# A change to a kernel

A Trainium2 kernel in raw Bass. Each change is traced through the code before it is run; then its result is given, and at the end why.

## The inputs

From the reference program:

~~~python
kernel_name = 'mk_hybrid_d1_jaxref_r8_9d83a1'
~~~

The reference program's inputs, by name, type and shape:

~~~text
L0_attn_a_x: float32 [8, 256, 128]
L0_attn_a_Wq: float32 [128, 128]
L0_attn_a_Wk: float32 [128, 128]
L0_attn_a_Wv: float32 [128, 128]
L0_attn_a_Wo: float32 [128, 128]
L0_attn_a_W_down_kv: float32 [128, 32]
L0_attn_a_W_up_k: float32 [32, 128]
L0_attn_a_W_up_v: float32 [32, 128]
L0_attn_b_in_proj_w: float32 [512, 128]
L0_attn_b_conv_w: float32 [256, 1, 4]
L0_attn_b_conv_b: float32 [256]
L0_attn_b_x_proj_w: float32 [96, 256]
L0_attn_b_dt_proj_w: float32 [256, 64]
L0_attn_b_dt_proj_b: float32 [256]
L0_attn_b_A_log: float32 [256, 16]
L0_attn_b_D: float32 [256]
L0_attn_b_out_proj_w: float32 [128, 256]
L0_attn_b_ffn_w1: float32 [512, 128]
L0_attn_b_ffn_b1: float32 [512]
L0_attn_b_ffn_w2: float32 [128, 512]
L0_attn_b_ffn_b2: float32 [128]
L0_ffn_gate_w: float32 [8, 128]
L0_ffn_gate_b: float32 [8]
L0_ffn_w1: float32 [8, 512, 128]
L0_ffn_b1: float32 [8, 512]
L0_ffn_w2: float32 [8, 128, 512]
L0_ffn_b2: float32 [8, 128]
~~~

## The kernel

This version passes the check below. Parts that the changes do not touch are left out, as marked.

~~~python
from contextlib import ExitStack
import concourse.bass as bass
from concourse import mybir
F32 = mybir.dt.float32
BF16 = mybir.dt.bfloat16
U32 = mybir.dt.uint32
BF16_ONE = 0x3F80
ALU = mybir.AluOpType
ACT = mybir.ActivationFunctionType
AX = mybir.AxisListType
P = 128
B, S = 8, 256
NTOK = B * S
NT = NTOK // P
QT = S // P
HEADS, HD = 16, 8
GROUPS, GH = 4, 4
CLAMP = 10000.0
EPS = 1e-5
BANK = 512
E_N, HID = 8, 512
HC = HID // P
SLOT_TILES = 24
DI, NS, DTR = 256, 16, 64
DC = DI // P
class Program:
# ... lines 27 to 36 left out
    def semaphores(self, prefix, names):
        return [self.sem(f"{prefix}_{n}") for n in names.split()]
def buffers(nc, stack, prefix):
    def sb(name, shape, dtype=F32):
        return stack.enter_context(nc.sbuf_tensor(f"{prefix}_{name}", shape, dtype))
# ... lines 42 to 44 left out
def load_phase(prog, d):
    nc = prog.nc
    (loaded, zeroed, scratch_cleared) = prog.semaphores("ld", "loaded zeroed scratch_cleared")
    with nc.Block() as block:
        @block.sync
        def _(sp):
            for q in range(4):
                tiles = slice(q * 4, q * 4 + 4)
                sp.dma_start(prog.x[:, tiles, :], d["x"].rearrange("(t p) c -> p t c", p=P)[:, tiles, :]).then_inc(loaded, 16)
            sp.dma_start(prog.ident[:, :], d["c_ident"]).then_inc(loaded, 16)
            sp.dma_start(prog.route_consts[:, :], d["c_route"]).then_inc(loaded, 16)
            sp.dma_start(prog.tri[:, :], d["c_tri"].bitcast(BF16)).then_inc(loaded, 16)
            sp.wait_ge(loaded, 16 * 7)
        @block.gpsimd
        def _(pool):
            pool.memset(prog.zeros[:, :], 0.0).then_inc(zeroed, 1)
            pool.memset(prog.ones_b[:, :], 1.0).then_inc(zeroed, 1)
            pool.memset(prog.inv_p[:, :], 1.0 / P).then_inc(zeroed, 1)
        @block.scalar
        def _(act):
            act.wait_ge(zeroed, 3)
            for q in range(0, SLOT_TILES, 4):
                act.dma_start(d["sorted_x"].rearrange("(j p) c -> p j c", p=P)[:, q:q + 4, :],
                              prog.zeros[:, :].rearrange("p (j c) -> p j c", j=4)).then_inc(scratch_cleared, 16)
            act.wait_ge(scratch_cleared, 16 * (SLOT_TILES // 4))
def norm_phase(prog, tag):
    nc = prog.nc
    x, xn, xnT = prog.x, prog.xn, prog.xnT
    (stats_done, moments_done, std_done, rstd_step, normed, transposed, evac_a, evac_v) = prog.semaphores(
        tag, "stats_done moments_done std_done rstd_step normed transposed evac_a evac_v")
    with ExitStack() as stack:
        sb, bank = buffers(nc, stack, tag)
# ... lines 77 to 84 left out
        block = stack.enter_context(nc.Block())
        @block.vector
        def _(dve):
# ... lines 88 to 97 left out
            dve.tensor_tensor(r2[:, :], r[:, :], r[:, :], ALU.mult).then_inc(rstd_step, 1)
            dve.wait_ge(rstd_step, 2)
            dve.tensor_tensor(r3[:, :], r2[:, :], var[:, :], ALU.mult).then_inc(rstd_step, 1)
            dve.wait_ge(rstd_step, 3)
            dve.tensor_scalar(r2[:, :], r3[:, :], -0.5, 1.5, ALU.mult, ALU.add).then_inc(rstd_step, 1)
            dve.wait_ge(rstd_step, 4)
            dve.tensor_tensor(r3[:, :], r2[:, :], r[:, :], ALU.mult).then_inc(rstd_step, 1)
            dve.wait_ge(rstd_step, 5)
            for t in range(NT):
                dve.tensor_scalar(xn[:, t, :], x[:, t, :], mom[:, t, 0:1], r3[:, t:t + 1],
                                  ALU.subtract, ALU.mult).then_inc(normed, 1)
            for q in (1, 3):
                dve.wait_ge(transposed, 4 * (q + 1))
                dve.tensor_copy(xnT[:, q * BANK:(q + 1) * BANK], tb[q][:, :]).then_inc(evac_v, 1)
        @block.tensor
        def _(pe):
            for t in range(NT):
                pe.wait_ge(normed, t + 1)
                pe.transpose(tb[t // 4][:, (t % 4) * P:(t % 4 + 1) * P], xn[:, t, :], prog.ident[:, :]).then_inc(transposed, 1)
        @block.scalar
        def _(act):
            act.wait_ge(moments_done, NT + 1)
            act.activation(std[:, :], var[:, :], ACT.Sqrt).then_inc(std_done, 1)
            for q in (0, 2):
                act.wait_ge(transposed, 4 * (q + 1))
                act.activation(xnT[:, q * BANK:(q + 1) * BANK], tb[q][:, :], ACT.Copy).then_inc(evac_a, 1)
def wait(engine, semaphore, value):
    if not isinstance(value, int) or value > 0:
        engine.wait_ge(semaphore, value)
def attention_phase(prog, d):
    nc = prog.nc
# ... lines 129 to 134 stand in the diff
        wkvT = sb("wkvT", [P, P])
        wvT = sb("wvT", [P, P])
        wdown = sb("wdown", [P, 32])
# ... lines 138 to 153 stand in the diff
        pr = [sb(f"pr{i}", [P, BANK]) for i in range(4)]
        prT = [sb(f"prT{i}", [P, BANK]) for i in range(8)]
        oT = sb("oT", [P, S])
        rden = sb("rden", [P, QT, GH])
        on = sb("on", [P, QT, P])
        onT = sb("onT", [P, S])
        score_b = [bank(f"score{i}") for i in range(2)]
        trans_b = [bank(f"trans{i}") for i in range(2)]
        out_b = [bank(f"out{i}") for i in range(2)]
# ... lines 163 to 198 stand in the diff
                pe.matmul(misc_b[0:32, 0:P], wdown[:, :], wkvT[:, :], start=True, stop=True).then_inc(eff_step, 1)
                pe.wait_ge(eff_evac, 1)
                pe.matmul(quad_b[:, 0:2 * P], downT[:, :], wup[:, :, :].rearrange("p a c -> p (a c)"),
                          start=True, stop=True).then_inc(eff_step, 1)
                pe.wait_ge(eff_evac, 2)
                for f in range(FILLS):
                    if f >= 4:
                        pe.wait_ge(evac_v if f % 2 else evac_a, (f - 4) // 2 + 1)
                    if f < 8:
                        w = wkv_eff[:, 0, :] if f % 2 else wq[:, :]
                        pe.matmul(proj_b[f % 4][:, :], w, xnT[:, (f // 2) * BANK:(f // 2 + 1) * BANK],
                                  start=True, stop=True).then_inc(projected_in, 1)
                    else:
                        for t in range(4):
                            tok = ((f - 8) * 4 + t) * P
                            last = pe.matmul(proj_b[f % 4][:, t * P:(t + 1) * P], xnT[:, tok:tok + P], wkv_eff[:, 1, :],
                                             start=True, stop=True)
                        last.then_inc(projected_in, 1)
            @block.scalar
            def _(act):
# ... lines 219 to 250 stand in the diff
                        wait(pe, exped, (b * H + n + 1) * QT)
                        wait(pe, pt_ready, b * H + n - 1)
                        for k in range(QT):
                            for q in range(QT):
                                last = pe.transpose(trans_b[n % 2][:, k * S + q * P:k * S + (q + 1) * P],
                                                    pr[n % 4][:, q * S + k * P:q * S + (k + 1) * P], ident[:, :])
                        last.then_inc(ptrans, 1)
                    g, at = (s - 7) // GH, (s - 7) % GH == 0
                    if at and live(g):
                        wait(pe, pt_ready, b * H + (g + 1) * GH)
                        wait(pe, vaug_ready, b * GROUPS + g + 1)
                        wait(pe, ot_ready, b * GROUPS + g - 1)
                        for k in range(QT):
                            for j in range(GH):
                                h = (g * GH + j) % H
                                last = pe.matmul(out_b[g % 2][32 * j:32 * j + 32, 0:S], vaug[:, k, h, :],
                                                 prT[h % 8][:, k * S:(k + 1) * S], start=(k == 0), stop=(k == QT - 1))
                        last.then_inc(attended, 1)
                    g, at = (s - 9) // GH, (s - 9) % GH == 0
                    if at and live(g):
                        wait(pe, ot_ready, b * GROUPS + g + 1)
                        wait(pe, normed, b * GROUPS + g)
                        for q in range(QT):
                            last = pe.transpose(quad_b[:, q * P:(q + 1) * P], oT[:, q * P:(q + 1) * P], ident[:, :])
                        last.then_inc(ot_trans, 1)
                    if s == 8 and live(-1):
                        wait(pe, normed, b * GROUPS)
                        for q in range(QT):
                            last = pe.transpose(misc_b[:, q * P:(q + 1) * P], on[:, q, :], ident[:, :])
                        last.then_inc(on_trans, 1)
                    if s == 10 and live(-1):
                        wait(pe, ont_ready, b)
                        for q in range(QT):
                            last = pe.matmul(misc_b[:, q * P:(q + 1) * P], onT[:, q * P:(q + 1) * P], wo[:, :],
                                             start=True, stop=True)
                        last.then_inc(projected, 1)
# ... lines 287 to 311 stand in the diff
                        if g >= 0:
                            wait(dve, on_trans, b)
                        heads = quad_b[:, 0:QT * P].rearrange("p (q j c) -> p q j c", q=QT, j=GH)
                        dve.reciprocal(rden[:, :, :], heads[:, :, :, HD]).then_inc(rden_ready, 1)
                        wait(dve, rden_ready, b * GROUPS + g + 1)
                        for q in range(QT):
                            last = dve.tensor_tensor(on[:, q, (g % GROUPS) * 32:(g % GROUPS + 1) * 32].rearrange("p (j c) -> p j c", j=GH),
                                                     heads[:, q, :, 0:HD],
                                                     rden[:, q, :].unsqueeze(2).to_broadcast([P, GH, HD]), ALU.mult)
                        last.then_inc(normed, 1)
                    if s == 11 and live(-1):
                        wait(dve, projected, b)
                        xs = x[:, bass.ds(b * QT - QT, QT), :]
                        dve.tensor_tensor(xs, misc_b[:, 0:QT * P].rearrange("p (q c) -> p q c", q=QT), xs, ALU.add).then_inc(added, 1)
            sequences(dve, steps)
# ... lines 327 to 345 stand in the diff
            sequence(0, True)
            with pool.Fori(1, B) as b:
# ... lines 348 to 354 stand in the diff
                        wait(act, negated, b * H + s + 1)
                        for q in range(QT):
                            act.activation(pr[s % 4][:, q * S:(q + 1) * S], sd[s % 4][:, q * S:(q + 1) * S], ACT.Exp,
                                           bias=negmax[:, s, q:q + 1]).then_inc(exped, 1)
                    n = s - 2
                    if live(n):
                        wait(act, ptrans, b * H + n + 1)
                        wait(act, attended, b * GROUPS + n // GH - 1)
                        act.activation(prT[n % 8][:, :], trans_b[n % 2][:, :], ACT.Copy).then_inc(pt_ready, 1)
                    g, at = (s - 7) // GH, (s - 7) % GH == 0
                    if at and live(g):
                        wait(act, attended, b * GROUPS + g + 1)
                        wait(act, ot_trans, b * GROUPS + g)
                        act.activation(oT[:, :], out_b[g % 2][:, 0:S], ACT.Copy).then_inc(ot_ready, 1)
                    if s == 9 and live(-1):
                        wait(act, on_trans, b)
                        act.activation(onT[:, :], misc_b[:, 0:S], ACT.Copy).then_inc(ont_ready, 1)
            sequences(act, steps)
R_LESS, R_THRESH, R_TILE, R_PART, R_ONES = 0, 8, 24, 48, 56
def experts_phase(prog, d, tag):
    nc = prog.nc
    x, xn, xnT, ident, rc = prog.x, prog.xn, prog.xnT, prog.ident, prog.route_consts
    U = 4
    WC = HID + HC * P + HC + 1
    with ExitStack() as stack:
        sb, bank = buffers(nc, stack, tag)
        gw = sb("gw", [P, E_N])
        gb = sb("gb", [P, E_N])
        logits = sb("logits", [P, NT, E_N])
        best = sb("best", [P, NT])
        work = sb("work", [P, NT, E_N])
        first = sb("first", [P, NT])
# ... lines 387 to 394 left out
        before = sb("before", [P, SLOT_TILES, E_N])
# ... lines 396 to 401 left out
        W = [sb(f"W{u}", [P, WC]) for u in range(U)]
# ... lines 403 to 405 left out
        (loaded, logits_done, onehot_done, counted, slots_done, owners_done, chain, scattered, sorted_loaded, transposed,
         evac_a, evac_v) = prog.semaphores(
            tag, "loaded logits_done onehot_done counted slots_done owners_done chain scattered sorted_loaded transposed evac_a evac_v")
        GROUPS_T = SLOT_TILES // 4
        with nc.Block() as block:
            @block.sync
            def _(sp):
                sp.dma_start(gw[:, :], d["gate_wT"]).then_inc(loaded, 16)
                sp.dma_start(gb[:, :], d["gate_b"].to_broadcast([P, E_N])).then_inc(loaded, 16)
                sp.wait_ge(scattered, 16 * NT)
                for q in range(GROUPS_T):
                    sp.dma_start(sorted_sb[:, q * 4:q * 4 + 4, :],
                                 d["sorted_x"].rearrange("(j p) c -> p j c", p=P)[:, q * 4:q * 4 + 4, :]).then_inc(sorted_loaded, 16)
            @block.tensor
            def _(pe):
                pe.wait_ge(loaded, 32)
                for t in range(NT):
                    last = pe.matmul(logit_b[:, t * E_N:(t + 1) * E_N], xnT[:, t * P:(t + 1) * P], gw[:, :], start=True, stop=True)
                last.then_inc(logits_done, 1)
# ... lines 425 to 429 left out
                for q in range(GROUPS_T):
                    if q >= 4:
                        pe.wait_ge(evac_v if q % 2 else evac_a, (q - 4) // 2 + 1)
                    for t in range(4):
                        last = pe.transpose(banks[q % 4][:, t * P:(t + 1) * P], sorted_sb[:, q * 4 + t, :], ident[:, :])
                    last.then_inc(transposed, 1)
            @block.vector
            def _(dve):
# ... lines 438 to 455 left out
                dve.tensor_tensor(onehot[:, :, :], less, over_e(first[:, :]), ALU.is_equal).then_inc(onehot_done, 1)
# ... lines 457 to 460 left out
                for e in range(E_N):
                    last = dve.tensor_tensor_scan(upto[:, e, :], rc[:, R_ONES:R_ONES + NT], total[:, :, e], 0.0, ALU.mult, ALU.add)
# ... lines 463 to 478 left out
                for q in range(1, GROUPS_T, 2):
                    dve.wait_ge(transposed, q + 1)
                    dve.tensor_copy(sortedT[:, q * BANK:(q + 1) * BANK], banks[q % 4][:, :]).then_inc(evac_v, 1)
            @block.gpsimd
            def _(pool):
                pool.wait_ge(slots_done, 1)
                for t in range(NT):
                    pool.indirect_dma_start(out=d["sorted_x"], out_offset=bass.IndirectOffsetOnAxis(ap=slot[:, t:t + 1], axis=0),
                                            in_=xn[:, t, :], in_offset=None).then_inc(scattered, 16)
            @block.scalar
            def _(act):
                for q in range(0, GROUPS_T, 2):
                    act.wait_ge(transposed, q + 1)
                    act.activation(sortedT[:, q * BANK:(q + 1) * BANK], banks[q % 4][:, :], ACT.Copy).then_inc(evac_a, 1)
# ... lines 493 to 497 left out
        with nc.Block() as block:
# ... lines 499 to 504 left out
            def _(sp):
                def fetch(i, u, first):
                    if not first:
                        sp.wait_ge(out_evac, i * U + (u - U + 1))
                    e = sp.value_load(owner[0:1, bass.ds(i * U + u, 1)], min_val=0, max_val=E_N - 1)
                    sp.dma_start(W[u][:, :], d["experts"][bass.ds(e * P, P), :]).then_inc(fetched[u], 16)
                sp.wait_ge(owners_done, 1)
                for u in range(U):
                    fetch(0, u, True)
                with sp.Fori(1, PASSES) as i:
                    for u in range(U):
                        fetch(i, u, False)
            @block.tensor
            def _(pe):
                def steps(i, numbers, live):
                    for s in numbers:
                        if live(s):
# ... lines 522 to 524 left out
                            for c in range(HC):
                                last = pe.matmul(banks[(s % 2) * 2 + c // 2][:, (c % 2) * P:(c % 2 + 1) * P],
# ... lines 527 to 530 left out
                        if live(n):
# ... lines 532 to 535 left out
                            for c in range(HC):
                                last = pe.matmul(banks[4 + u % 2][:, 0:P], W[u][:, HID + c * P:HID + (c + 1) * P], hT[u][:, c, :],
# ... lines 538 to 541 left out
            def _(act):
                def steps(i, numbers, live):
                    for s in numbers:
                        if live(s):
                            wait(act, out_done, i * U + s - U + 1)
                            wait(act, hidden_done, i * U + s + 1)
                            for c in (0, 1):
                                last = act.activation(hT[s][:, c, :], banks[(s % 2) * 2][:, c * P:(c + 1) * P], ACT.Relu,
# ... lines 550 to 558 left out
            def _(dve):
                def steps(i, numbers, live):
                    for s in numbers:
                        if live(s):
                            wait(dve, out_done, i * U + s - U + 1)
                            wait(dve, hidden_done, i * U + s + 1)
                            for c in (2, 3):
                                last = dve.tensor_scalar(hT[s][:, c, :], banks[(s % 2) * 2 + 1][:, (c - 2) * P:(c - 1) * P],
                                                         W[s][:, 2 * HID + c:2 * HID + c + 1], 0.0, ALU.add, ALU.max)
                            last.then_inc(relu_v, 1)
                passes(dve, steps)
        with nc.Block() as block:
            y_sorted = sorted_sb
            @block.tensor
            def _(pe):
                for q in range(GROUPS_T):
                    for t in range(4):
                        last = pe.transpose(banks[q][:, t * P:(t + 1) * P], yT[:, (q * 4 + t) * P:(q * 4 + t + 1) * P], ident[:, :])
                    last.then_inc(back_transposed, 1)
            @block.scalar
            def _(act):
                for q in range(0, GROUPS_T, 2):
                    act.wait_ge(back_transposed, q + 1)
                    act.activation(y_sorted[:, q * 4:q * 4 + 4, :].rearrange("p j c -> p (j c)"), banks[q][:, :], ACT.Copy).then_inc(back_a, 1)
            @block.vector
            def _(dve):
                for q in range(1, GROUPS_T, 2):
                    dve.wait_ge(back_transposed, q + 1)
                    dve.tensor_copy(y_sorted[:, q * 4:q * 4 + 4, :].rearrange("p j c -> p (j c)"), banks[q][:, :]).then_inc(back_v, 1)
                dve.wait_ge(y_fetched, 16 * NT)
                dve.tensor_tensor(x[:, :, :], x[:, :, :], y_tok[:, :, :], ALU.add).then_inc(added, 1)
            @block.sync
            def _(sp):
                for q in range(GROUPS_T):
                    sp.wait_ge(back_v if q % 2 else back_a, q // 2 + 1)
                    sp.dma_start(d["sorted_y"].rearrange("(j p) c -> p j c", p=P)[:, q * 4:q * 4 + 4, :],
                                 y_sorted[:, q * 4:q * 4 + 4, :]).then_inc(y_stored, 16)
            @block.gpsimd
            def _(pool):
                pool.wait_ge(y_stored, 16 * GROUPS_T)
                for t in range(NT):
                    pool.indirect_dma_start(out=y_tok[:, t, :], out_offset=None, in_=d["sorted_y"],
                                            in_offset=bass.IndirectOffsetOnAxis(ap=slot[:, t:t + 1], axis=0)).then_inc(y_fetched, 16)
def mamba_phase(prog, d):
# ... lines 603 to 606 left out
    with ExitStack() as stack:
        sb, _ = buffers(nc, stack, "m")
# ... lines 609 to 637 left out
            def _(sp):
                for dst, src in ((w_in[:, :], d["in_projT"]), (conv_w[:, :, :], d["conv_w"]), (conv_b[:, :], d["conv_b"]),
                                 (w_x[:, :, :], d["x_projT"]), (w_dt[:, :], d["dt_projT"]), (b_dt[:, :], d["dt_b"]),
                                 (a_log[:, :, :], d["A_log"]), (skip[:, :], d["D"]), (w_out[:, :, :], d["out_projT"]),
                                 (f_w1[:, :], d["ffn_w1T"]), (f_b1[:, :], d["ffn_b1"]), (f_w2[:, :, :], d["ffn_w2T"]),
                                 (f_b2[:, :], d["ffn_b2"]), (pick[:, :, :], d["c_pick"].bitcast(BF16))):
                    sp.dma_start(dst, src).then_inc(loaded, 16)
            @block.tensor
            def _(pe):
                pe.wait_ge(loaded, 16 * 14)
                for g in range(G):
                    for c in range(4):
                        if g >= 2:
                            if c < DC:
                                pe.wait_ge(conv_done, (g - 2) * DC + c + 1)
                            else:
                                pe.wait_ge(res_done, (g - 2) * DC + c - DC + 1)
                        pe.matmul(xz_b[g % 2][c][:, :], w_in[:, c * P:(c + 1) * P], xnT[:, g * BANK:(g + 1) * BANK],
                                  start=True, stop=True).then_inc(xz_done, 1)
# ... lines 657 to 693 left out
        with ExitStack() as inner:
# ... lines 695 to 701 left out
            middle = sbi("middle", [32, BANK], BF16)
# ... lines 703 to 710 left out
            def _(pe):
# ... lines 712 to 717 left out
                for g in range(G):
                    wait(pe, dt_copied, g - 1)
                    wait(pe, bc_copied, g - 1)
                    for c in range(DC):
                        last = pe.matmul(xd_b[g % 2][0:DTR + 2 * NS, :], w_x[:, c, :], u[:, c, g * BANK:(g + 1) * BANK],
# ... lines 723 to 750 left out
            def _(dve):
                dve.wait_ge(a_done, 1)
                dve.tensor_scalar(a_neg[:, :, :], a_exp[:, :, :], -1.0, None, ALU.mult).then_inc(a_negated, 1)
                steps = [0]
                def split(instruction):
                    steps[0] += 1
                    instruction.then_inc(split_step, 1)
                    dve.wait_ge(split_step, steps[0])
                for g in range(G + 1):
                    if g < G:
                        cols = slice(g * BANK, (g + 1) * BANK)
# ... lines 762 to 794 left out
        with ExitStack() as inner:
# ... lines 796 to 811 left out
            def cols(g):
# ... lines 813 to 819 left out
            def _(pe):
                def steps(g, numbers, live):
                    for s in numbers:
# ... lines 823 to 829 left out
                        if live(k):
# ... lines 831 to 834 left out
                            last = pe.matmul(y_b[c][:, :], ident[:, :], hc[k % 8][:, :], start=(n == 0), stop=(n == NS - 1))
# ... lines 836 to 838 left out
            def _(act):
                act.wait_ge(dA_zeroed, 2)
                def steps(g, numbers, live):
                    for s in numbers:
# ... lines 843 to 851 left out
                        act.activation(dA_b[s % 2][:, :].rearrange("p (a s) -> p a s", a=GS)[:, :, 1:S],
                                       delta_cur[c][:, :, 1:S], ACT.Exp,
                                       scale=a_neg[:, c, n:n + 1]).then_inc(dA_done, 1)
                passes(act, steps)
            @block.sync
            def _(sp):
                def one_pass(g):
                    for c in range(DC):
                        wait(sp, dA_done, g * NUNITS - (DC - 1 - c))
                        sp.dma_start(delta_cur[c][:, :, :].rearrange("p a s -> p (a s)"), delta[:, c, cols(g)]).then_inc(delta_loaded[c], 16)
                one_pass(0)
                with sp.Fori(1, G) as g:
                    one_pass(g)
# ... lines 865 to 880 left out
            def _(dve):
                for i in range(2):
                    dve.memset(dA_b[i][:, :], 0.0).then_inc(dA_zeroed, 1)
                def steps(g, numbers, live):
# ... lines 885 to 910 left out
        with ExitStack() as inner:
# ... lines 912 to 931 left out
            def _(pe):
                def out_proj(g):
                    wait(pe, m_copied, g - 1)
                    for c in range(DC):
                        last = pe.matmul(m_b[g % 2][:, :], w_out[:, c, :], yz[:, c, g * BANK:(g + 1) * BANK],
                                         start=(c == 0), stop=(c == DC - 1))
                    last.then_inc(m_done, 1)
                out_proj(0)
                for g in range(G):
# ... lines 941 to 947 left out
                    for c in range(HC):
                        pe.wait_ge(gelu_done, g * HC + c + 1)
                        last = pe.matmul(o_b[:, :], f_w2[:, c, :], gl[g % 2][c][:, :], start=(c == 0), stop=(c == HC - 1))
                    last.then_inc(f2_done, 1)
                pe.wait_ge(moments, B)
                pe.matmul(s_b[:, 0:B], prog.inv_p[:, :], mom[:, :, 0], start=True, stop=True).then_inc(mean_done, 1)
                pe.wait_ge(dev_step, 3)
                pe.wait_ge(mean_copied, 1)
                pe.matmul(s_b[:, B:2 * B], prog.inv_p[:, :], part_var[:, :], start=True, stop=True).then_inc(var_done, 1)
                for t in range(NT):
                    pe.wait_ge(c_normed, t // QT + 1)
                    pe.transpose(f_b[t // 4][:, (t % 4) * P:(t % 4 + 1) * P], cn[:, t, :], ident[:, :]).then_inc(c_trans, 1)
            @block.scalar
            def _(act):
                for g in range(G):
# ... lines 963 to 965 left out
                    act.activation(mT[g % 2][:, :], m_b[g % 2][:, :], ACT.Copy).then_inc(m_copied, 1)
# ... lines 967 to 973 left out
            def _(dve):
# ... lines 975 to 986 left out
                dve.tensor_copy(mean[:, :], s_b[:, 0:B]).then_inc(mean_copied, 1)
                dve.wait_ge(mean_copied, 1)
                dve.tensor_tensor(dev[:, :], mom[:, :, 0], mean[:, :], ALU.subtract).then_inc(dev_step, 1)
                dve.wait_ge(dev_step, 1)
                dve.tensor_tensor(dev2[:, :], dev[:, :], dev[:, :], ALU.mult).then_inc(dev_step, 1)
# ... lines 992 to 994 left out
                dve.tensor_scalar(var[:, :], s_b[:, B:2 * B], EPS, None, ALU.add).then_inc(var_copied, 1)
# ... lines 996 to 998 left out
                for b in range(B):
                    dve.tensor_scalar(cn[:, b * QT:(b + 1) * QT, :].rearrange("p q s -> p (q s)"), cT[:, b, :], mean[:, b:b + 1],
                                      rstd[:, b:b + 1], ALU.subtract, ALU.mult).then_inc(c_normed, 1)
# ... lines 1002 to 1005 left out
def program(nc, d, stop_after=None):
    with ExitStack() as stack:
        prog = Program(nc)
        sb, _ = buffers(nc, stack, "g")
        prog.x = sb("x", [P, NT, P])
        prog.xn = sb("xn", [P, NT, P])
        prog.xnT = sb("xnT", [P, NTOK])
        prog.ident = sb("ident", [P, P])
        prog.zeros = sb("zeros", [P, 4 * P])
        prog.inv_p = sb("inv_p", [P, P])
        prog.ones_b = sb("ones_b", [P, P], BF16)
        prog.tri = sb("tri", [P, P], BF16)
        prog.route_consts = sb("route_consts", [P, 80])
# ... lines 1019 to 1033 left out
        prog.phase(store_phase, d)
def store_phase(prog, d):
    (stored,) = prog.semaphores("st", "stored")
    with prog.nc.Block() as block:
        @block.sync
        def _(sp):
            for q in range(4):
                tiles = slice(q * 4, q * 4 + 4)
                sp.dma_start(d["out"].rearrange("(t p) c -> p t c", p=P)[:, tiles, :], prog.x[:, tiles, :]).then_inc(stored, 16)
            sp.wait_ge(stored, 64)
def layout(inputs):
    import numpy as np
# ... lines 1046 to 1056 stand in the diff
    out["gate_b"] = a("L0_ffn_gate_b").reshape(1, E_N)
    w1 = a("L0_ffn_w1").transpose(0, 2, 1)
    w2 = a("L0_ffn_w2").transpose(0, 2, 1).reshape(E_N, HC, P, P).transpose(0, 2, 1, 3).reshape(E_N, P, HC * P)
    b1 = a("L0_ffn_b1").reshape(E_N, HC, P).transpose(0, 2, 1)
    b2 = a("L0_ffn_b2").reshape(E_N, P, 1)
    out["experts"] = np.ascontiguousarray(np.concatenate([w1, w2, b1, b2], axis=2).reshape(E_N * P, HID + HC * P + HC + 1))
    def halves(m):
        return np.ascontiguousarray(m.reshape(DC, P, -1).transpose(1, 0, 2))
    out["in_projT"] = np.ascontiguousarray(a("L0_attn_b_in_proj_w").T)
    out["conv_w"] = halves(a("L0_attn_b_conv_w").reshape(DI, 4))
    out["conv_b"] = halves(a("L0_attn_b_conv_b")).reshape(P, DC)
    out["x_projT"] = halves(a("L0_attn_b_x_proj_w").T)
    out["dt_projT"] = np.ascontiguousarray(a("L0_attn_b_dt_proj_w").T)
    out["dt_b"] = halves(a("L0_attn_b_dt_proj_b")).reshape(P, DC)
    out["A_log"] = halves(a("L0_attn_b_A_log"))
    out["D"] = halves(a("L0_attn_b_D")).reshape(P, DC)
    out["out_projT"] = halves(a("L0_attn_b_out_proj_w").T)
    out["ffn_w1T"] = np.ascontiguousarray(a("L0_attn_b_ffn_w1").T)
    out["ffn_b1"] = np.ascontiguousarray(a("L0_attn_b_ffn_b1").reshape(HC, P).T)
    out["ffn_w2T"] = np.ascontiguousarray(a("L0_attn_b_ffn_w2").T.reshape(HC, P, P).transpose(1, 0, 2))
    out["ffn_b2"] = a("L0_attn_b_ffn_b2").reshape(P, 1)
    pick = (np.arange(96)[:, None] % 32 == np.arange(32)[None, :])[:, :, None]
    out["c_pick"] = np.ascontiguousarray(np.broadcast_to(pick, (96, 32, P))).astype(np.uint16) * np.uint16(BF16_ONE)
    p, s = np.arange(P), np.arange(S)
    q = s.reshape(QT, P)
# ... lines 1082 to 1088 stand in the diff
    route[:, R_THRESH:R_THRESH + NT] = np.arange(NT) * P
    route[:, R_TILE:R_TILE + SLOT_TILES] = np.arange(SLOT_TILES)
    route[:, R_PART] = p
    route[:, R_ONES:] = 1.0
    out["c_route"] = route
# ... lines 1094 to 1099 stand in the diff
    import concourse.bacc as bacc
    from concourse.bass_utils import run_bass_kernel_spmd
    nc = bacc.Bacc("TRN2", target_bir_lowering=False, num_devices=1)
    arrays = layout(inputs)
    d = {name: nc.dram_tensor(name, a.shape, mybir.dt.from_np(a.dtype), kind="ExternalInput").ap() for name, a in arrays.items()}
    d["out"] = nc.dram_tensor("out", (NTOK, P), F32, kind="ExternalOutput").ap()
    program(nc, scratch(nc, d))
    result = run_bass_kernel_spmd(nc, [arrays], core_ids=[0])
    return result.results[0]["out"].reshape(B, S, P)
~~~

## The check

Each version is built for the chip and then run in the instruction-level simulator with its race detector on. The run must end, and the outputs must be finite and agree with the reference within bounds. A version can fail by a data race, a semaphore race, a deadlock, NaN or inf, wrong values, a read of memory that it has not written, or a refusal by the build. The simulator fills memory that was never written with NaN and refuses most reads of bytes that still belong to an earlier tile.

## Change 1, to the kernel above

~~~diff
--- before.py
+++ after.py
@@ -129,6 +129,7 @@
     x, xnT, ident = prog.x, prog.xnT, prog.ident
     SCALE = 1.0 / (128.0 ** 0.5 + 1e-08)
     H = HEADS
+    ROWS = 9 * HD
     with ExitStack() as stack:
         sb, bank = buffers(nc, stack, "at")
         wq = sb("wq", [P, P])
@@ -138,16 +139,16 @@
         wup = sb("wup", [32, 2, P])
         wo = sb("wo", [P, P])
         decay = sb("decay", [P, QT, S])
-        headmask = sb("headmask", [P, HEADS])
         downT = sb("downT", [32, P])
         wkv_eff = sb("wkv_eff", [P, 2, P])
-        qT = sb("qT", [P, NTOK])
-        kT = sb("kT", [P, NTOK])
+        whole = [sb(f"whole{i}", [P, BANK]) for i in range(4)]
+        rest = [sb(f"rest{i}", [P, BANK]) for i in range(4)]
+        parts = [[sb(f"part{a}{i}", [P, NTOK], BF16) for i in range(3)] for a in "qk"]
+        stack_q = [sb(f"stack_q{i}", [ROWS, HEADS, S], BF16) for i in range(2)]
+        stack_k = [sb(f"stack_k{i}", [ROWS, HEADS, S], BF16) for i in range(2)]
         v = sb("v", [P, NT, P])
-        q_cur = sb("q_cur", [P, S])
-        qm = sb("qm", [P, HEADS, S])
         vaug = sb("vaug", [P, QT, HEADS, 32])
-        sc = [sb(f"sc{i}", [P, BANK]) for i in range(2)]
+        sc = [sb(f"sc{i}", [P, BANK]) for i in range(4)]
         sd = [sb(f"sd{i}", [P, BANK]) for i in range(4)]
         rowmax = sb("rowmax", [P, HEADS, QT])
         negmax = sb("negmax", [P, HEADS, QT])
@@ -163,36 +164,64 @@
         quad_b = bank("quad")
         misc_b = bank("misc")
         proj_b = [*score_b, *trans_b]
-        (wloaded, wsum, eff_step, eff_evac, vones, projected_in, evac_a, evac_v) = prog.semaphores(
-            "atw", "wloaded wsum eff_step eff_evac vones projected_in evac_a evac_v")
+        (wloaded, wsum, eff_step, eff_evac, vones, projected_in, evac_a, evac_v, high_done, rest_done, middle_done,
+         low_done, written) = prog.semaphores(
+            "atw", "wloaded wsum eff_step eff_evac vones projected_in evac_a evac_v high_done rest_done middle_done low_done written")
         with nc.Block() as block:
             FILLS = 2 * NTOK // BANK + NT // 4
             @block.sync
             def _(sp):
                 for dst, src in ((wkvT[:, :], d["WkT"]), (wvT[:, :], d["WvT"]), (wdown[:, :], d["W_down"]),
                                  (wup[:, 0, :], d["W_up_k"]), (wup[:, 1, :], d["W_up_v"]), (wq[:, :], d["Wq"]), (wo[:, :], d["Wo"]),
-                                 (headmask[:, :], d["c_headmask"]), (decay[:, :, :], d["c_decay"])):
+                                 (decay[:, :, :], d["c_decay"])):
                     sp.dma_start(dst, src).then_inc(wloaded, 16)
+                for f in range(8):
+                    for i, (done, level) in enumerate(((high_done, f + 1), (middle_done, f + 1), (low_done, f + 1))):
+                        sp.wait_ge(done, level)
+                        b = f // 2 * 2
+                        sp.dma_start(d["parts"][f % 2, b:b + 2, i * P:(i + 1) * P, :].rearrange("b p s -> p b s"),
+                                     parts[f % 2][i][:, (f // 2) * BANK:(f // 2 + 1) * BANK].rearrange("p (b s) -> p b s", b=2),
+                                     ).then_inc(written, 16)
+                sp.wait_ge(written, 16 * 24)
             @block.gpsimd
             def _(pool):
                 pool.memset(vaug[:, :, :, :], 0.0).then_inc(vones, 1)
                 pool.wait_ge(vones, 1)
                 pool.memset(vaug[:, :, :, HD:HD + 1], 1.0).then_inc(vones, 1)
+                for f in range(8):
+                    pool.wait_ge(middle_done, f + 1)
+                    _, middle, low = parts[f % 2]
+                    cols = slice((f // 2) * BANK, (f // 2 + 1) * BANK)
+                    pool.tensor_tensor(low[:, cols], rest[f % 4][:, :], middle[:, cols], ALU.subtract).then_inc(low_done, 1)
             @block.vector
             def _(dve):
-                dve.wait_ge(wloaded, 16 * 9)
+                dve.wait_ge(wloaded, 16 * 8)
                 dve.tensor_tensor(wkvT[:, :], wkvT[:, :], wvT[:, :], ALU.add).then_inc(wsum, 1)
                 dve.wait_ge(eff_step, 1)
                 dve.tensor_copy(downT[:, :], misc_b[0:32, 0:P]).then_inc(eff_evac, 1)
                 dve.wait_ge(eff_step, 2)
                 dve.tensor_copy(wkv_eff[:, :, :], quad_b[:, 0:2 * P].rearrange("p (a c) -> p a c", a=2)).then_inc(eff_evac, 1)
+                def split(f):
+                    cols = slice((f // 2) * BANK, (f // 2 + 1) * BANK)
+                    high, middle, _ = parts[f % 2]
+                    dve.wait_ge(evac_v if f % 2 else evac_a, f // 2 + 1)
+                    dve.tensor_copy(high[:, cols], whole[f % 4][:, :]).then_inc(high_done, 1)
+                    dve.wait_ge(high_done, f + 1)
+                    wait(dve, low_done, f - 3)
+                    dve.tensor_tensor(rest[f % 4][:, :], whole[f % 4][:, :], high[:, cols], ALU.subtract).then_inc(rest_done, 1)
+                    dve.wait_ge(rest_done, f + 1)
+                    dve.tensor_copy(middle[:, cols], rest[f % 4][:, :]).then_inc(middle_done, 1)
                 for f in range(1, FILLS, 2):
                     dve.wait_ge(projected_in, f + 1)
                     if f < 8:
-                        dst = kT[:, (f // 2) * BANK:(f // 2 + 1) * BANK]
+                        dst = whole[f % 4][:, :]
+                        wait(dve, rest_done, f - 3)
                     else:
                         dst = v[:, (f - 8) * 4:(f - 7) * 4, :].rearrange("p t c -> p (t c)")
                     dve.tensor_copy(dst, proj_b[f % 4][:, :]).then_inc(evac_v, 1)
+                    if f < 8:
+                        split(f - 1)
+                        split(f)
             @block.tensor
             def _(pe):
                 pe.wait_ge(wsum, 1)
@@ -219,32 +248,52 @@
                 for f in range(0, FILLS, 2):
                     act.wait_ge(projected_in, f + 1)
                     if f < 8:
-                        act.activation(qT[:, (f // 2) * BANK:(f // 2 + 1) * BANK], proj_b[f % 4][:, :], ACT.Copy,
-                                       scale=SCALE).then_inc(evac_a, 1)
+                        wait(act, rest_done, f - 3)
+                        act.activation(whole[f % 4][:, :], proj_b[f % 4][:, :], ACT.Copy, scale=SCALE).then_inc(evac_a, 1)
                     else:
                         act.activation(v[:, (f - 8) * 4:(f - 7) * 4, :].rearrange("p t c -> p (t c)"), proj_b[f % 4][:, :],
                                        ACT.Copy).then_inc(evac_a, 1)
-        (q_copied, qm_ready, vaug_ready, scored, clipped, decayed, negated, exped, ptrans, pt_ready, attended, ot_ready,
+        (stacked, vaug_ready, scored, clipped, decayed, negated, exped, ptrans, pt_ready, attended, ot_ready,
          ot_trans, rden_ready, normed, on_trans, ont_ready, projected, added) = prog.semaphores(
-            "at", "q_copied qm_ready vaug_ready scored clipped decayed negated exped ptrans pt_ready attended ot_ready "
+            "at", "stacked vaug_ready scored clipped decayed negated exped ptrans pt_ready attended ot_ready "
                   "ot_trans rden_ready normed on_trans ont_ready projected added")
         block = stack.enter_context(nc.Block())
         LAST_STEP = 12
         def sequences(engine, steps):
-            steps(0, range(H), lambda n: n >= 0)
-            with engine.Fori(1, B) as b:
-                steps(b, range(H), lambda n: True)
-            steps(B, range(LAST_STEP), lambda n: n < 0)
+            steps(0, range(H), lambda n: n >= 0, 0)
+            with engine.Fori(1, B - 1, 2) as b:
+                for half in (1, 0):
+                    steps(b + 1 - half, range(H), lambda n: True, half)
+            steps(B - 1, range(H), lambda n: True, (B - 1) % 2)
+            steps(B, range(LAST_STEP), lambda n: n < 0, 0)
+        NSTACK = 4
+        @block.sync
+        def _(sp):
+            def stack_up(b, half):
+                wait(sp, scored, b * H - H)
+                wait(sp, stacked, b * NSTACK * 16)
+                q_parts, k_parts = (d["parts"][a, bass.ds(b, 1), :, :].rearrange("b (r h) s -> (b r) (h s)", h=H) for a in (0, 1))
+                for i in range(3):
+                    sp.dma_start(stack_q[half][i * 3 * HD:(i + 1) * 3 * HD, :, :].rearrange("p h s -> p (h s)"),
+                                 q_parts[i * HD:(i + 1) * HD, :].unsqueeze(0).to_broadcast([3, HD, H * S])).then_inc(stacked, 16)
+                sp.dma_start(stack_k[half][:, :, :].rearrange("p h s -> p (h s)"),
+                             k_parts.unsqueeze(0).to_broadcast([3, 3 * HD, H * S])).then_inc(stacked, 16)
+            stack_up(0, 0)
+            with sp.Fori(1, B - 1, 2) as b:
+                for half in (1, 0):
+                    stack_up(b + 1 - half, half)
+            stack_up(B - 1, (B - 1) % 2)
         @block.tensor
         def _(pe):
-            def steps(b, numbers, live):
+            def steps(b, numbers, live, half):
                 for s in numbers:
                     if live(s):
-                        wait(pe, qm_ready, b * H + s + 1)
+                        if s == 0:
+                            wait(pe, stacked, (b + 1) * NSTACK * 16)
                         wait(pe, clipped, b * H + s - 1)
                         for q in range(QT):
-                            last = pe.matmul(score_b[s % 2][:, q * S:(q + 1) * S], qm[:, s, q * P:(q + 1) * P],
-                                             kT[:, bass.ds(b * S, S)], start=True, stop=True)
+                            last = pe.matmul(score_b[s % 2][:, q * S:(q + 1) * S], stack_q[half][:, s, q * P:(q + 1) * P],
+                                             stack_k[half][:, s, :], start=True, stop=True)
                         last.then_inc(scored, 1)
                     n = s - 3
                     if live(n):
@@ -287,25 +336,24 @@
             sequences(pe, steps)
         @block.vector
         def _(dve):
-            def steps(b, numbers, live):
+            def steps(b, numbers, live, half):
                 for s in numbers:
                     if live(s):
                         wait(dve, scored, b * H + s + 1)
-                        dve.tensor_scalar(sc[s % 2][:, :], score_b[s % 2][:, :], -CLAMP, CLAMP, ALU.max, ALU.min).then_inc(clipped, 1)
+                        dve.tensor_scalar(sc[s % 4][:, :], score_b[s % 2][:, :], -CLAMP, CLAMP, ALU.max, ALU.min).then_inc(clipped, 1)
+                    n = s - 2
+                    if live(n):
+                        wait(dve, decayed, (b * H + n + 1) * QT)
+                        dve.tensor_scalar(negmax[:, n % H, :], rowmax[:, n % H, :], -1.0, None, ALU.mult).then_inc(negated, 1)
                     n = s - 1
-                    if live(n) or live(s):
-                        if live(s):
-                            wait(dve, clipped, b * H + s + 1)
-                            wait(dve, exped, (b * H + s - 3) * QT)
-                        if live(n):
-                            wait(dve, decayed, (b * H + n + 1) * QT)
-                            dve.tensor_scalar(negmax[:, n % H, :], rowmax[:, n % H, :], -1.0, None, ALU.mult).then_inc(negated, 1)
-                    if live(s):
+                    if live(n):
+                        wait(dve, clipped, b * H + n + 1)
+                        wait(dve, exped, (b * H + n - 3) * QT)
                         for q in range(QT):
                             dve.tensor_tensor_reduce(
-                                out=sd[s % 4][:, q * S:(q + 1) * S], in0=sc[s % 2][:, q * S:(q + 1) * S], in1=decay[:, q, :],
+                                out=sd[n % 4][:, q * S:(q + 1) * S], in0=sc[n % 4][:, q * S:(q + 1) * S], in1=decay[:, q, :],
                                 scale=1.0, scalar=-3.0e38, op0=ALU.mult, op1=ALU.max,
-                                accum_out=rowmax[:, s, q:q + 1]).then_inc(decayed, 1)
+                                accum_out=rowmax[:, n % H, q:q + 1]).then_inc(decayed, 1)
                     g, at = (s - 11) // GH, (s - 11) % GH == 0
                     if at and live(g):
                         wait(dve, ot_trans, b * GROUPS + g + 1)
@@ -327,19 +375,9 @@
         @block.gpsimd
         def _(pool):
             def sequence(b, first):
-                pool.wait_ge(qm_ready, b * H) if not first else None
-                pool.wait_ge(wloaded, 16 * 9)
-                pool.tensor_copy(q_cur[:, :], qT[:, bass.ds(b * S, S)]).then_inc(q_copied, 1)
                 for g in range(GROUPS):
-                    for h in range(g * GH, (g + 1) * GH):
-                        pool.wait_ge(q_copied, b + 1)
-                        if not first:
-                            pool.wait_ge(scored, b * H - H + h + 1)
-                        pool.tensor_tensor(qm[:, h, :], q_cur[:, :], headmask[:, h:h + 1].to_broadcast([P, S]),
-                                           ALU.mult).then_inc(qm_ready, 1)
                     if not first:
                         pool.wait_ge(attended, b * GROUPS - GROUPS + g + 1)
-                    pool.wait_ge(wloaded, 16 * 9)
                     pool.tensor_copy(vaug[:, :, g * GH:(g + 1) * GH, 0:HD],
                                      v[:, bass.ds(b * QT, QT), g * 32:(g + 1) * 32].rearrange("p q (j c) -> p q j c", j=GH),
                                      ).then_inc(vaug_ready, 1)
@@ -348,7 +386,7 @@
                 sequence(b, False)
         @block.scalar
         def _(act):
-            def steps(b, numbers, live):
+            def steps(b, numbers, live, half):
                 for s in numbers:
                     if live(s):
                         wait(act, ptrans, b * H + s - 3)
@@ -1046,11 +1084,12 @@
     def a(name):
         return np.asarray(inputs[name])
     out = {"x": a("L0_attn_a_x").reshape(NTOK, P)}
-    out["Wq"] = a("L0_attn_a_Wq")
+    by_head_last = np.arange(P).reshape(HEADS, HD).T.reshape(P)
+    out["Wq"] = np.ascontiguousarray(a("L0_attn_a_Wq")[:, by_head_last])
     out["WkT"] = np.ascontiguousarray(a("L0_attn_a_Wk").T)
     out["WvT"] = np.ascontiguousarray(a("L0_attn_a_Wv").T)
     out["W_down"] = a("L0_attn_a_W_down_kv")
-    out["W_up_k"] = a("L0_attn_a_W_up_k")
+    out["W_up_k"] = np.ascontiguousarray(a("L0_attn_a_W_up_k")[:, by_head_last])
     out["W_up_v"] = a("L0_attn_a_W_up_v")
     out["Wo"] = a("L0_attn_a_Wo")
     out["gate_wT"] = np.ascontiguousarray(a("L0_ffn_gate_w").T)
@@ -1082,7 +1121,6 @@
     distance = np.abs(q.T[:, :, None].astype(np.float32) - s[None, None, :].astype(np.float32))
     out["c_decay"] = np.exp(np.float32(-0.01 * 0.01) * distance).astype(np.float32)
     out["c_ident"] = np.eye(P, dtype=np.float32)
-    out["c_headmask"] = (p[:, None] // HD == np.arange(HEADS)[None, :]).astype(np.float32)
     out["c_tri"] = (p[:, None] < p[None, :]).astype(np.uint16) * np.uint16(BF16_ONE)
     route = np.zeros((P, 80), np.float32)
     route[:, R_LESS:R_LESS + E_N] = np.arange(E_N) - E_N
@@ -1094,6 +1132,7 @@
     return out
 def scratch(nc, d):
     d["sorted_x"] = nc.dram_tensor("sorted_x", (SLOT_TILES * P, P), F32, kind="Internal").ap()
+    d["parts"] = nc.dram_tensor("parts", (2, B, 3 * P, S), BF16, kind="Internal").ap()
     d["sorted_y"] = nc.dram_tensor("sorted_y", (SLOT_TILES * P, P), F32, kind="Internal").ap()
     return d
 def kernel(**inputs):
~~~

### Trace

1. The diff in order.
 - `ROWS = 72` is new. `headmask`, `qT`, `kT`, `q_cur` and `qm` go. `whole`, `rest`, `parts`, `stack_q` and `stack_k` come, and `sc` grows to four.
 - First block: the weight load drops to 8 DMAs. SP stores 24 pieces to `d["parts"]`, Pool makes `low`, DVE runs `split`, and PE is untouched.
 - ACT writes `whole` for even fills.
 - `sequences` now walks 0, then pairs (1,2), (3,4), (5,6), then 7, then the tail, with a `half`. SP gains `stack_up`. PE scores read the stacks.
 - DVE delays the reduce to n = s-1 and `negmax` to n = s-2.
 - Pool loses the qm work. ACT changes only its signature.
 - Host: Wq and W_up_k columns are permuted, and `c_headmask` goes. `parts` [2, 8, 384, 256] BF16 is declared as Internal.

2. Weight count: wkvT, wvT, wdown, two wup, wq, wo and decay make 8, and DVE waits `16 * 8`. Pool's dropped `wloaded` waits went with headmask; Pool now reads only `v`, written in the earlier Block. Closed.

3. `split` rotation. At f=1 DVE copies whole[1], then split(0) waits evac_a 1, and split(1) waits evac_v 1. Each split raises high_done, rest_done and middle_done in fill order 0..7. Reuse of whole[0] by fill 4 on ACT: `wait(act, rest_done, f - 3)` asks 1, so fill 0's subtraction has finished, and its high copy was awaited before that. Reuse of rest[0] by fill 4 asks low_done 1, so Pool has read it, and Pool itself waited for middle_done 1. The last trip, f=7, asks low_done 4. Pool does not depend on SP's stores, so nothing circles. Pool's operands are all SBUF, so the Trainium skill's ban on Pool in PSUM is not touched.

4. DRAM round trip. SP waits high, middle and low to f+1 before each store. f=6 writes batches 6 and 7 of array 0. `sp.wait_ge(written, 16 * 24)` follows all 24 stores, and the next Block reads them on SP afterwards. The Trainium skill says a full completion increment is what shows that data has landed; this wait asks for every one. Closed.

5. Values. Permuted columns give row d*16+h, so part row i*128+d*16+h becomes r = i*8+d under `(r h)`. stack_q holds each q part three times, stack_k holds all 24 k rows three times, so 72 rows give every product q_i·k_j. Head h is picked in the free dimension. The sum of three bf16 pieces carries nearly all fp32 bits. The values hold.

6. Stack reuse. Batch b uses half b%2: the loop gives b odd to half 1 and b+1 to half 0, and 7 goes to half 1. `wait(sp, scored, b * H - H)` for b=2 asks 16, so batch 0 is scored. `stacked` at b*64 keeps one batch in flight. PE asks (b+1)*64 at s=0. No mixed increments. Growth is 77,824 bytes added against 33,856 removed; the printed buffers leave clear space under 208 KiB.

7. sc and sd on DVE. Reduce n waits clipped n+1. The clip of head n+4 rewrites sc[n%4] two steps after `negmax` n awaited decayed (n+1)*2, so the reads are complete. sd[n%4] asks exped (n-3)*2, so the exp of n-4 is done. rowmax and negmax indices use n % H. Memory order holds.

8. The delay of negmax by one step needs the whole cross-engine loop traced. Could some engine now wait for something one step too late? `negated` for head s is raised at DVE step s+2, after that step's `wait(dve, scored, b * H + s + 1)`, that is, after PE has scored head s+2. So ACT's exp of head s requires PE to have passed step s+1 entirely.
 - PE transposes: step s+1 handles n = s-2 and needs the exp of s-2 only. Fine.
 - Attend: PE step s+1 needs heads through s-3 copied, at ACT step s-1. Fine.
 - oT: PE step 9 waits ot_ready for g=0 from ACT step 7. ACT's exp 7 needs DVE step 9, which needs score 9; PE issues that score at the top of step 9, before the wait. Fine.
 - DVE step 11 waits ot_trans from PE step 9, after its own negmax. Fine.

9. The output projection remains. ACT at s=9 runs, in order, `wait(act, negated, b * H + s + 1)`, the exps, the prT copy, and only then `if s == 9 and live(-1)` with `then_inc(ont_ready, 1)`. PE at s=10 scores head 10, then reaches `wait(pe, ont_ready, b)`.
 Batch 0: `live` is n >= 0, so live(-1) is false and neither line runs.
 Batch 1: PE step 10 waits ont_ready 1. The only first increment is ACT step 9 of batch 1. ACT step 9 first waits negated 16+10 = 26, the negmax of head 9 (the 26th, as 16 came from batch 0). DVE does that at s=11, n=9. Its step 11 opens with a wait for scored 16+12 = 28, the score of head 11, which PE issues at step 11. PE is held in step 10.
 The cycle is PE step 10 → ACT step 9 → DVE step 11 → PE step 11.

10. Test of that cycle. Could DVE do negmax 9 earlier? The clip and its `scored` wait stand before the `n = s - 2` block, in one in-order queue; at step 10 DVE does only negmax 8. Could ACT do the onT copy earlier? It is program-ordered after the exps, and `wait_ge` on negated stands in the same stream. Could PE score 11 early? Its wait for ont_ready precedes step 11 in its stream. Is ont_ready raised elsewhere? The printed lines give only this one. In the old order negmax n = s-1 ran at DVE step 10, needing score 10, which PE issues ahead of its wait, so the old loop just cleared; one more step of delay closes it.
 The count is certain: with b=1, negated stops at 25 and scored at 27.

11. Weighing. No ordering fault was found in the first Block or in batch 0. Two shape details remain with the builder: the [3, 8, 4096] broadcast source against a [24, 4096] target, and the k form of it. They are unsettled but have equal element counts. The cycle of step 9 is met on every schedule in batch 1. The forecast is a hang: the engines wait on each other in the attention loop.

Verdict before the run: it deadlocks (chance of passing: 3 in 100).

### Result

The version deadlocked.

~~~text
DeadlockException: Deadlock detected!
simulate(): machine quiescent with 16 timeline(s) still parked — deadlock:
  Core 0: DVE waits for PE, PE waits for ACT, ACT waits for DVE.
  The program has branches, so an instruction said to be still to come may never run.
  Core 0: DVE is stuck at I-1881 (TensorScalarPtr, kernel.py:343): at_scored (Sem115) is 27 and must be >= 28. PE I-744 (Matmult, kernel.py:295) adds 1 on each pass of its loop, and PE is stuck in that loop at I-933; 47 more instructions would add to it.
  Core 0: PE is stuck at I-933 (Matmult, kernel.py:333): at_ont_ready (Sem128) is 0 and must be >= 1. ACT I-2669 (Activation, kernel.py:409) would add 1, but comes 4 instructions after I-2663, where ACT is stuck; 3 more instructions would add to it.
  Core 0: ACT is stuck at I-2663 (Activation, kernel.py:395): at_negated (Sem118) is 25 and must be >= 26. DVE I-1727 (TensorScalarPtr, kernel.py:347) adds 1 on each pass of it
~~~

## Trying a fix

Steps 9 and 10 found it: DVE at at_scored 27 of 28, PE at at_ont_ready 0 of 1, ACT at at_negated 25 of 26. PE's output projection must follow the score of head 11, so it moves to step 11, keeping the delayed negmax.

~~~diff
--- before.py
+++ after.py
@@ -328,5 +328,5 @@
                             last = pe.transpose(misc_b[:, q * P:(q + 1) * P], on[:, q, :], ident[:, :])
                         last.then_inc(on_trans, 1)
-                    if s == 10 and live(-1):
+                    if s == 11 and live(-1):
                         wait(pe, ont_ready, b)
                         for q in range(QT):
~~~

PE now issues score 11 before waiting for ont_ready, so DVE step 11 can raise negated to 26 and ACT step 9 can finish. DVE's projected wait comes after that negmax, and the tail's range(12) still includes step 11. PE's attend wait for head 7 also needs ACT step 9 and clears likewise. Semaphore totals and space stay unchanged. What remains is a fault hidden later, in the stack reuse or the values. Chance of passing: 88 in 100.

The patched version passed the check.

The passing run confirms the forecast: PE issues the score of head 11 before it waits for `ont_ready`. The patch cures the fault and keeps the delayed `negmax`. It gives up the one-step lead of PE's projection over DVE's add, as both now stand at step 11. Moving ACT's `onT` copy of step 9 ahead of that step's `negated` wait is another place to mend, which no run tested. The patched version was not run on a chip.

## Why change 1 failed

The rule comes from the code: each engine runs its stream in order, so a wait may not stand ahead of work that its own increment needs. Before the change, DVE's `negmax` of head 9 ran in step 10 and needed only score 10, which PE issues before its wait in that step; that order protected the same lines.

A chip would hang too (not run); the Trainium skill's page on debugging hangs lists unsatisfiable semaphore waits as a cause.

The trace in hindsight. The forecast was right, and steps 9 and 10 decided it. One clause of step 8 is too narrow: the PE transposes need not "the exp of s-2 only" but also `wait(pe, pt_ready, b * H + n - 1)`, which ACT step s-2 meets, so the conclusion stands. Step 4 is too broad where it has SP wait for all three counters before each store: the high piece of a fill is stored after `high_done` alone, the middle piece after `middle_done` as well, and only the low piece after all three. Each piece is still complete before its own store, so that conclusion stands too. The recount of step 6 agrees (77,824 bytes added, 33,856 removed). Step 11 left the broadcast shapes of `stack_up` to the builder; the failing version built and ran into batch 1, so the builder accepts them. The patched version keeps the lines of steps 3, 6 and 7 as they were, and its passing run supports those rotations, and the values of step 5, through all eight batches.

To carry over. When a software-pipelined loop delays one stage by a step, recompute for each later wait in the other engines which step its increment now needs, and check that this step's inputs are issued before the wait, in a batch where the previous batch's tail lines are live.
